# A change to a kernel

A Trainium2 kernel in Tile for eight cores. Each change is traced through the code before it is run; then its result is given, and at the end why.

## The inputs

From the reference program:

~~~python
kernel_name = 'mk_prb_d1_jaxref_r4_0041d0'
~~~

The reference program's inputs, by name, type and shape, before any split over the cores:

~~~text
L0_attn_x: bfloat16 [4, 2048, 256]
L0_attn_w_q: bfloat16 [256, 256]
L0_attn_w_k: bfloat16 [256, 256]
L0_attn_w_v: bfloat16 [256, 256]
L0_attn_w_o: bfloat16 [256, 256]
L0_ffn_weight: bfloat16 [256, 256]
L0_ffn_bias: bfloat16 [256]
L0_ffn_delta_w: bfloat16 [256, 8]
L0_ffn_delta_act: bfloat16 [1]
~~~

## The kernel

This version passes the check below.

~~~python
import math
import concourse.bass as bass
import concourse.tile as tile
from concourse import mybir
F32 = mybir.dt.float32
BF16 = mybir.dt.bfloat16
I16 = mybir.dt.int16
I32 = mybir.dt.int32
ALU = mybir.AluOpType
ACTF = mybir.ActivationFunctionType
AX = mybir.AxisListType
N_CORES = 8
HEADS, HD, D = 16, 16, 256
OWN = 1024
NKT = 16
NPAIR = 8
LN2 = math.log(2.0)
QSCALE = 0.25 * 128.0 / LN2
EXP_SCALE = LN2 / 128.0
MARGIN = 70.0
SHIFTS = (0, 43, 85)
Y_BIAS = 16045.7606
D_KTS = (1, 4, 7, 10, 13)
GROUPS5 = (((0, 2), 1), ((3, 5), 4), ((6, 8), 7), ((9, 11), 10), ((12, 14, 15), 13))
def input_shard_spec():
    return {"L0_attn_x": (("core_a", "core_b"), None, None)}
def kernel(tc, ins, outs):
    nc = tc.nc
    out = outs[0]
    xf = ins["L0_attn_x"][:, :, :].flatten_outer_dims()
    pid = nc.sync.partition_id()
    cst = tc.alloc_tile_pool(name="cst", bufs=1)
    wrk = tc.alloc_tile_pool(name="wrk", bufs=3)
    pp = tc.alloc_tile_pool(name="pp", bufs=11)
    pd = tc.alloc_tile_pool(name="pd", bufs=4)
    ps_a = tc.alloc_tile_pool(name="ps_a", bufs=2, space=bass.MemoryType.PSUM)
    ps_d = tc.alloc_tile_pool(name="ps_d", bufs=3, space=bass.MemoryType.PSUM)
    ps_o = tc.alloc_tile_pool(name="ps_o", bufs=1, space=bass.MemoryType.PSUM)
    pools = [ps_o, ps_d, ps_a, pd, pp, wrk, cst]
    nc.scalar.preload_act_table_set("natural_log_exp_and_others")
    def misc_ps(shape, dtype=F32):
        return ps_d.tile(shape, dtype, tag="d", name="misc")
    def big_ps(shape):
        return ps_a.tile(shape, F32, tag="a", name="big")
    x_sb = cst.tile([128, 16, D], BF16, name="x_sb")
    own0 = nc.sync.snap((pid % 2) * OWN)
    oth0 = nc.sync.snap(OWN - (pid % 2) * OWN)
    for g in range(4):
        base = own0 if g < 2 else oth0
        rows = xf[bass.ds(base + (g % 2) * 512, 512), :]
        nc.sync.dma_start(
            out=x_sb[:, g * 4 : g * 4 + 4, :],
            in_=rows.rearrange("(t p) d -> p t d", p=128),
        )
    wraw = {}
    for nm in ("w_k", "w_q", "w_v", "w_o"):
        t = cst.tile([128, 2, D], BF16, name=nm)
        nc.scalar.dma_start(out=t[:], in_=ins["L0_attn_" + nm][:, :].rearrange("(c p) i -> p c i", p=128))
        wraw[nm] = t
    wf_raw = cst.tile([128, 2, D], BF16, name="wf_raw")
    nc.gpsimd.dma_start(out=wf_raw[:], in_=ins["L0_ffn_weight"][:, :].rearrange("(c p) i -> p c i", p=128))
    dw = cst.tile([128, 2, 8], BF16, name="dw")
    nc.gpsimd.dma_start(out=dw[:], in_=ins["L0_ffn_delta_w"][:, :].rearrange("(c p) i -> p c i", p=128))
    bias_sb = cst.tile([1, D], BF16, name="bias_sb")
    nc.gpsimd.dma_start(out=bias_sb[:], in_=ins["L0_ffn_bias"][:].rearrange("(a i) -> a i", a=1))
    da = cst.tile([128, 1], BF16, name="da")
    nc.gpsimd.dma_start(out=da[:], in_=ins["L0_ffn_delta_act"][:].rearrange("(a i) -> a i", a=1).to_broadcast([128, 1]))
    ones_f = cst.tile([128, 128], F32, name="ones_f")
    nc.gpsimd.memset(ones_f[:], 1.0)
    id_f = cst.tile([128, 128], F32, name="id_f")
    nc.gpsimd.affine_select(out=id_f[:], in_=ones_f[:], compare_op=ALU.is_equal, fill=0.0, base=0,
                            pattern=[[-1, 128]], channel_multiplier=1)
    ident = cst.tile([128, 128], BF16, name="ident")
    nc.vector.tensor_copy(ident[:], id_f[:])
    eps_t = cst.tile([128, 1], F32, name="eps_t")
    nc.gpsimd.memset(eps_t[:], 1e-5)
    tiny_t = cst.tile([128, 1], F32, name="tiny_t")
    nc.gpsimd.memset(tiny_t[:], 1e-18)
    ones512 = cst.tile([128, 512], BF16, name="ones512")
    nc.gpsimd.memset(ones512[:], 1.0)
    e_k = cst.tile([128, 64], BF16, name="e_k")
    nc.gpsimd.memset(e_k[:], 0.0)
    nc.gpsimd.memset(e_k[0:1, 16:17], 1.0)
    nc.gpsimd.memset(e_k[0:1, 48:49], 1.0)
    sel = cst.tile([128, 2, 17], BF16, name="sel")
    for j in range(2):
        nc.vector.tensor_add(sel[:, j, :], ident[:, 32 * j : 32 * j + 17], ident[:, 64 + 32 * j : 64 + 32 * j + 17])
    v_sb = cst.tile([128, NKT, HEADS, 32], BF16, name="v_sb")
    nc.gpsimd.memset(v_sb[:], 1.0)
    wqt = cst.tile([128, 2, HEADS, 32], BF16, name="wqt")
    wkt = cst.tile([128, 2, HEADS, 32], BF16, name="wkt")
    nc.gpsimd.memset(wqt[:], 0.0)
    nc.gpsimd.memset(wkt[:], 0.0)
    cpl = cst.tile([128, 8, HEADS, 32], BF16, name="cpl")
    nc.gpsimd.memset(cpl[:], 0.0)
    mv = cst.tile([128, 16, 2], F32, name="mv")
    rstd = cst.tile([128, 16], F32, name="rstd")
    nbias = cst.tile([128, 16], F32, name="nbias")
    xt = cst.tile([128, 2, 2048], BF16, name="xt")
    def layernorm(g):
        for t in range(4 * g, 4 * g + 4):
            st = wrk.tile([128, 6], F32, tag="bn", name="st")
            nc.vector.bn_stats(st[:], x_sb[:, t, :])
            nc.vector.bn_aggr(mv[:, t, :], st[:])
        sl = slice(4 * g, 4 * g + 4)
        lnv = wrk.tile([128, 4], F32, tag="lnv", name="lnv")
        nc.scalar.activation(lnv[:], mv[:, sl, 1], ACTF.Ln, bias=eps_t[:])
        nc.scalar.activation(rstd[:, sl], lnv[:], ACTF.Exp, scale=-0.5)
        nc.vector.scalar_tensor_tensor(nbias[:, sl], mv[:, sl, 0], -1.0, rstd[:, sl], op0=ALU.mult, op1=ALU.mult)
        xn_bf = wrk.tile([128, 4, D], BF16, tag="xn", name="xn_bf", bufs=2)
        for t in range(4 * g, 4 * g + 4):
            nc.vector.tensor_scalar(xn_bf[:, t - 4 * g, :], x_sb[:, t, :], rstd[:, t : t + 1], nbias[:, t : t + 1],
                                    op0=ALU.mult, op1=ALU.add)
        for fc in range(2):
            tp = misc_ps([128, 512], BF16)
            for i in range(4):
                nc.tensor.transpose(tp[:, i * 128 : (i + 1) * 128],
                                    xn_bf[:, i, fc * 128 : (fc + 1) * 128], ident[:])
            nc.scalar.copy(xt[:, fc, g * 512 : (g + 1) * 512], tp[:])
    def transpose_w(src):
        tp = misc_ps([128, 2, D], BF16)
        for fc in range(2):
            for c in range(2):
                nc.tensor.transpose(tp[:, fc, c * 128 : (c + 1) * 128], src[:, c, fc * 128 : (fc + 1) * 128], ident[:])
        return tp
    def pad_heads(dst, tp):
        for fc in range(2):
            nc.vector.tensor_copy(dst[:, fc, :, 0:16], tp[:, fc, :].rearrange("p (h d) -> p h d", h=HEADS))
    pad_heads(wkt, transpose_w(wraw["w_k"]))
    pad_heads(wqt, transpose_w(wraw["w_q"]))
    def simple_t(nm):
        t = cst.tile([128, 2, D], BF16, name=nm + "t")
        nc.vector.tensor_copy(t[:], transpose_w(wraw[nm])[:])
        return t
    wqf = simple_t("w_q")
    wkf = simple_t("w_k")
    wvt = simple_t("w_v")
    for g in range(4):
        layernorm(g)
    k2 = cst.tile([128, HEADS, 16], F32, name="k2")
    q2 = cst.tile([128, 8, HEADS], F32, name="q2")
    def norms2(wt, t, dst):
        ps = misc_ps([128, D])
        for fc in range(2):
            nc.tensor.matmul(ps[:], lhsT=xt[:, fc, t * 128 : (t + 1) * 128], rhs=wt[:, fc, :], start=fc == 0, stop=fc == 1)
        sq = wrk.tile([128, D], F32, tag="sq", name="sq")
        nc.scalar.activation(sq[:], ps[:], ACTF.Square)
        nc.vector.tensor_reduce(dst, sq[:].rearrange("p (h d) -> p h d", h=HEADS), axis=AX.X, op=ALU.add)
    def shifts():
        kmx = cst.tile([128, HEADS], F32, name="kmx")
        nc.vector.tensor_reduce(kmx[:], k2[:], axis=AX.X, op=ALU.max)
        tp = misc_ps([16, 128])
        nc.tensor.transpose(tp[:], kmx[:], id_f[:])
        km1 = cst.tile([16, 1], F32, name="km1")
        nc.vector.tensor_reduce(km1[:], tp[:], axis=AX.X, op=ALU.max)
        kd = cst.tile([16, 16], F32, name="kd")
        nc.vector.tensor_scalar_mul(kd[:], id_f[0:16, 0:16], km1[:])
        kb = misc_ps([128, 16])
        nc.tensor.matmul(kb[:], lhsT=ones_f[0:16, :], rhs=kd[:], start=True, stop=True)
        lnk = cst.tile([128, HEADS], F32, name="lnk")
        nc.scalar.activation(lnk[:], kb[:], ACTF.Ln, bias=tiny_t[:])
        lnq = cst.tile([128, 8, HEADS], F32, name="lnq")
        nc.scalar.activation(lnq[:], q2[:], ACTF.Ln, bias=tiny_t[:])
        nc.vector.tensor_add(lnq[:], lnq[:], lnk[:].unsqueeze(1).to_broadcast([128, 8, HEADS]))
        nc.scalar.activation(lnq[:], lnq[:], ACTF.Exp, scale=0.5)
        nc.vector.tensor_scalar(cpl[:, :, :, 16], lnq[:], -1.0, 4.0 * MARGIN, op0=ALU.mult, op1=ALU.add)
    for t in range(16):
        norms2(wkf, t, k2[:, :, t])
        if t < 8:
            norms2(wqf, t, q2[:, t, :])
    qts, kts = [], []
    for p in range(NPAIR):
        qts.append(cst.tile([128, OWN], BF16, name=f"qt{p}"))
        kts.append(cst.tile([128, OWN], BF16, name=f"kt{p}"))
    xt_kt = xt[:].rearrange("p f (a b t) -> p f a b t", b=2, t=128)
    def proj_k(p):
        ps = big_ps([128, 2, 512])
        for m in range(2):
            for fc in range(2):
                for c in range(2):
                    nc.tensor.matmul(ps[64 * c : 64 * c + 64, m, :],
                                     lhsT=wkt[:, fc, 2 * p : 2 * p + 2, :].rearrange("p h d -> p (h d)"),
                                     rhs=xt_kt[:, fc, 4 * m : 4 * m + 4, c, :], start=fc == 0, stop=False)
            for c in range(2):
                nc.tensor.matmul(ps[64 * c : 64 * c + 64, m, :], lhsT=e_k[:], rhs=ones512[:], start=False, stop=True)
        nc.scalar.copy(kts[p][:], ps[:].rearrange("p a b -> p (a b)"))
    def proj_q(p, qb, eng):
        ps = misc_ps([128, 512])
        for fc in range(2):
            for c in range(2):
                o = ps[64 * c : 64 * c + 64, :]
                nc.tensor.matmul(o, lhsT=wqt[:, fc, 2 * p : 2 * p + 2, :].rearrange("p h d -> p (h d)"),
                                 rhs=xt[:, fc, qb * 512 : (qb + 1) * 512], start=fc == 0, stop=fc == 1)
            if fc == 1:
                continue
            for t in range(4):
                for c in range(2):
                    o = ps[64 * c : 64 * c + 64, :]
                    nc.tensor.matmul(o[:, t * 128 : (t + 1) * 128],
                                     lhsT=cpl[:, qb * 4 + t, 2 * p : 2 * p + 2, :].rearrange("p h d -> p (h d)"),
                                     rhs=ident[:], start=False, stop=False)
        dst = qts[p][:, qb * 512 : (qb + 1) * 512]
        if eng == "act":
            nc.scalar.mul(dst, ps[:], QSCALE)
        else:
            nc.vector.tensor_scalar_mul(dst, ps[:], QSCALE)
    def proj_v(k4):
        ps = big_ps([128, 4, D])
        for i in range(4):
            kt = 4 * k4 + i
            for fc in range(2):
                nc.tensor.matmul(ps[:, i, :], lhsT=xt[:, fc, kt * 128 : (kt + 1) * 128], rhs=wvt[:, fc, :],
                                 start=fc == 0, stop=fc == 1)
        src = ps[:].rearrange("p k (h d) -> p (k h) d", h=HEADS)
        dst = v_sb[:, 4 * k4 : 4 * k4 + 4, :, 0:16].rearrange("p k h d -> p (k h) d")
        nc.scalar.copy(dst, src)
    v_x = cst.tile([128, len(D_KTS), 2, HEADS, 32], BF16, name="v_x")
    def scaled_v(i):
        for z in range(2):
            nc.gpsimd.tensor_scalar(v_x[:, i, z, :, :], v_sb[:, D_KTS[i], :, :], 2.0 ** (-SHIFTS[z + 1] / 128.0), 0.0,
                                    op0=ALU.mult, op1=ALU.add)
    for k in range(4):
        proj_v(k)
    for i in range(len(D_KTS)):
        scaled_v(i)
    for p in range(NPAIR):
        proj_k(p)
    shifts()
    proj_q(0, 0, "dve")
    wot = simple_t("w_o")
    def fp4_quant(xs, dst_q, n):
        mg = wrk.tile([128, n], I32, tag="mg", name="mg", bufs=1)
        nc.vector.tensor_single_scalar(mg[:], xs.bitcast(I32), 0x7F800000, op=ALU.bitwise_and)
        mgf = wrk.tile([128, n], F32, tag="mgf", name="mgf", bufs=1)
        nc.vector.tensor_scalar(mgf[:], mg[:].bitcast(F32), 1.0, 1.5 * 2.0**22, op0=ALU.max, op1=ALU.mult)
        nc.gpsimd.tensor_add(xs, xs, mgf[:])
        nc.gpsimd.tensor_sub(dst_q, xs, mgf[:])
        yield
        yield
    def block_scale(src3, nb, scale_out, inv_out, fac):
        am = wrk.tile([128, nb], F32, tag="am", name="am")
        nc.vector.tensor_reduce(am[:], src3, axis=AX.X, op=ALU.max, apply_absolute_value=True)
        nc.vector.tensor_scalar_max(am[:], am[:], 1e-30)
        ei = wrk.tile([128, nb], I32, tag="ei", name="ei")
        nc.vector.tensor_single_scalar(ei[:], am[:].bitcast(I32), 0x7F800000, op=ALU.bitwise_and)
        nc.vector.tensor_scalar_mul(scale_out, ei[:].bitcast(F32), 0.25)
        sf = wrk.tile([128, nb], F32, tag="sf", name="sf")
        if fac is None:
            nc.vector.tensor_copy(sf[:], scale_out)
        elif fac.shape[-1] == 1:
            nc.vector.tensor_scalar_mul(sf[:], scale_out, fac)
        else:
            nc.vector.tensor_mul(sf[:], scale_out, fac)
        nc.vector.reciprocal(inv_out, sf[:])
        return sf
    def exp2_tanh(dst, src, n):
        a = wrk.tile([128, n], F32, tag="et", name="et")
        nc.scalar.activation(a[:], src, ACTF.Exp, scale=8.0)
        nc.vector.tensor_scalar_add(a[:], a[:], 1.0)
        nc.vector.reciprocal(a[:], a[:])
        nc.vector.tensor_scalar(a[:], a[:], -LN2, 0.5 * LN2, op0=ALU.mult, op1=ALU.add)
        nc.scalar.activation(dst, a[:], ACTF.Exp)
    fac_a = cst.tile([128, 1], F32, name="fac_a")
    exp2_tanh(fac_a[:], da[:], 1)
    fac_w = cst.tile([128, 16], F32, name="fac_w")
    exp2_tanh(fac_w[:], dw[:].rearrange("p c b -> p (c b)"), 16)
    wfq = cst.tile([128, 2, D], BF16, name="wfq")
    wft = cst.tile([128, 2, D], BF16, name="wft")
    def ffn_weight():
        n = 2 * D
        w32 = wrk.tile([128, n], F32, tag="xs", name="w32", bufs=2)
        src3 = wf_raw[:].rearrange("p c (b k) -> p (c b) k", k=32)
        sc = wrk.tile([128, 16], F32, tag="sc", name="sc")
        inv = wrk.tile([128, 16], F32, tag="inv", name="inv")
        sf = block_scale(src3, 16, sc[:], inv[:], fac_w[:])
        nc.vector.tensor_scalar_mul(sf[:], sf[:], fac_a[:])
        w3 = w32[:].rearrange("p (b k) -> p b k", k=32)
        nc.gpsimd.tensor_mul(w3, src3, inv[:].unsqueeze(2).to_broadcast([128, 16, 32]))
        nc.gpsimd.tensor_scalar(w32[:], w32[:], 6.0, -6.0, op0=ALU.min, op1=ALU.max)
        yield
        yield
        yield
        q = wrk.tile([128, n], F32, tag="q", name="q", bufs=2)
        yield from fp4_quant(w32[:], q[:], n)
        nc.gpsimd.tensor_mul(wfq[:].rearrange("p c (b k) -> p (c b) k", k=32), q[:].rearrange("p (b k) -> p b k", k=32),
                             sf[:].unsqueeze(2).to_broadcast([128, 16, 32]))
        yield
        yield
        yield
        nc.vector.tensor_copy(wft[:], transpose_w(wfq)[:])
        yield
    xq_t = cst.tile([128, 2, OWN], BF16, name="xq_t")
    def ffn_act(t2):
        n = 2 * D
        xs = wrk.tile([128, n], F32, tag="xs", name="xs", bufs=2)
        for i in range(2):
            t = 2 * t2 + i
            nc.gpsimd.tensor_scalar(xs[:, i * D : (i + 1) * D], x_sb[:, t, :], rstd[:, t : t + 1], nbias[:, t : t + 1],
                                    op0=ALU.mult, op1=ALU.add)
        yield
        x3 = xs[:].rearrange("p (b k) -> p b k", k=32)
        sc = wrk.tile([128, 16], F32, tag="sc", name="sc")
        inv = wrk.tile([128, 16], F32, tag="inv", name="inv")
        block_scale(x3, 16, sc[:], inv[:], fac_a[:])
        nc.gpsimd.tensor_mul(x3, x3, inv[:].unsqueeze(2).to_broadcast([128, 16, 32]))
        nc.gpsimd.tensor_scalar(xs[:], xs[:], 6.0, -6.0, op0=ALU.min, op1=ALU.max)
        yield
        yield
        yield
        q = wrk.tile([128, n], F32, tag="q", name="q", bufs=2)
        yield from fp4_quant(xs[:], q[:], n)
        xq = wrk.tile([128, n], BF16, tag="xq", name="xq", bufs=2)
        nc.gpsimd.tensor_mul(xq[:].rearrange("p (b k) -> p b k", k=32), q[:].rearrange("p (b k) -> p b k", k=32),
                             sc[:].unsqueeze(2).to_broadcast([128, 16, 32]))
        yield
        yield
        tp = misc_ps([128, 2, D], BF16)
        for fc in range(2):
            for i in range(2):
                nc.tensor.transpose(tp[:, fc, i * 128 : (i + 1) * 128],
                                    xq[:, i * D + fc * 128 : i * D + (fc + 1) * 128], ident[:])
        nc.vector.tensor_copy(xq_t[:, :, t2 * D : (t2 + 1) * D], tp[:])
        yield
    recips = cst.tile([128, 16, 4, 2], F32, name="recips")
    lsum = cst.tile([128, 16, 4, 2], F32, name="lsum")
    attn = [cst.tile([128, 4, D], BF16, name=f"attn{qb}") for qb in range(2)]
    def qk(ps_ap, qb, p, kt, j):
        c, i = kt % 2, kt // 2
        r = slice(64 * c + 32 * j, 64 * c + 32 * j + 32)
        nc.tensor.matmul(ps_ap, lhsT=kts[p][r, i * 128 : (i + 1) * 128],
                         rhs=qts[p][r, qb * 512 : (qb + 1) * 512], start=True, stop=True)
    class Group:
        def __init__(self, qb, p, akts, dkt, first, last):
            self.qb, self.p, self.akts, self.dkt, self.first, self.last = qb, p, akts, dkt, first, last
            self.pa, self.pd = [], None
    groups = []
    for b in range(16):
        gl = GROUPS5
        for gi, (ak, dk) in enumerate(gl):
            groups.append(Group(b // NPAIR, b % NPAIR, ak, dk, gi == 0, gi == len(gl) - 1))
    steps = [(g, a) for g in range(len(groups)) for a in range(len(groups[g].akts))]
    a_ps, d_ps = {}, {}
    o_tiles = {}
    def emit_qk_a(s):
        g, a = steps[s]
        G = groups[g]
        t = ps_a.tile([128, 2, 512], F32, tag="a", name="s_a")
        a_ps[s] = t
        for j in range(2):
            qk(t[:, j, :], G.qb, G.p, G.akts[a], j)
        if a < 2:
            t = ps_d.tile([128, 512], F32, tag="d", name="s_d")
            d_ps[s] = t
            qk(t[:], G.qb, G.p, G.dkt, a)
    def emit_exp(s):
        g, a = steps[s]
        G = groups[g]
        pt = pp.tile([128, 2, 512], BF16, tag="p", name="pt")
        nc.scalar.activation(pt[:], a_ps.pop(s)[:], ACTF.Exp, scale=EXP_SCALE)
        blk = G.qb * NPAIR + G.p
        pv_queue.append((s + 1, blk, v_sb[:, G.akts[a]], pt[:]))
        if a < 2:
            if a == 0:
                G.pd = [pd.tile([128, 2, 512], I16, tag=f"y{z}", name=f"y{z}") for z in range(3)]
            y = G.pd
            nc.vector.tensor_scalar(y[0][:, a, :], d_ps.pop(s)[:], Y_BIAS, 0.0, op0=ALU.add, op1=ALU.max)
            if a == 1:
                nc.vector.tensor_single_scalar(y[1][:], y[0][:], SHIFTS[1], op=ALU.add)
                nc.gpsimd.tensor_scalar(y[2][:], y[0][:], 1.0, float(SHIFTS[2]), op0=ALU.mult, op1=ALU.add)
                d = D_KTS.index(G.dkt)
                for z, lag in enumerate((1, 2, 4)):
                    v = v_sb[:, G.dkt] if z == 0 else v_x[:, d, z - 1]
                    pv_queue.append((s + lag, blk, v, y[z][:].bitcast(BF16)))
    pv_queue = []
    pv_state = {"blk": 0, "done": 0}
    def emit_pv(s):
        blk = pv_state["blk"]
        qb, p = blk // NPAIR, blk % NPAIR
        total = NKT + 2 * len(D_KTS)
        ready = [x for x in pv_queue if x[0] <= s and x[1] == blk]
        n = 4 if len(ready) >= 4 else 2
        if len(ready) < 2:
            return False
        if blk not in o_tiles:
            o_tiles[blk] = ps_o.tile([128, 512], F32, tag="o", name="o_acc")
        o = o_tiles[blk]
        for k, x in enumerate(ready[:n]):
            pv_queue.remove(x)
            c = k % 2
            for j in range(2):
                r = slice(32 * (2 * c + j), 32 * (2 * c + j) + 32)
                nc.tensor.matmul(o[r, :], lhsT=x[2][:, 2 * p + j, :], rhs=x[3][:, j, :],
                                 start=pv_state["done"] < 2, stop=pv_state["done"] >= total - 2)
            pv_state["done"] += 1
        if pv_state["done"] < total:
            return False
        pv_state["blk"], pv_state["done"] = blk + 1, 0
        return True
    def norm_copy(qb, p):
        o = o_tiles.pop(qb * NPAIR + p)
        osb = wrk.tile([128, 512], BF16, tag="osb", name="osb", bufs=2)
        nc.vector.tensor_copy(osb[:], o[:])
        return osb
    def norm_rest(qb, p, osb):
        nt = misc_ps([128, 4, 2, 17])
        for c in range(4):
            nc.tensor.matmul(nt[:, c, :, :].rearrange("p a b -> p (a b)"), lhsT=osb[:, c * 128 : (c + 1) * 128],
                             rhs=sel[:].rearrange("p a b -> p (a b)"), start=True, stop=True)
        rc = recips[:, qb * 8 + p, :, :]
        ls = lsum[:, qb * 8 + p, :, :]
        nc.vector.tensor_scalar_max(ls, nt[:, :, :, 16], 1e-36)
        nc.vector.reciprocal(rc, ls)
        nc.vector.tensor_mul(
            attn[qb][:, :, 2 * p * HD : (2 * p + 2) * HD].rearrange("p c (a b) -> p c a b", a=2),
            nt[:, :, :, 0:16], rc.unsqueeze(3).to_broadcast([128, 4, 2, 16]))
    every = [cst.tile([128, N_CORES, 4, D], BF16, name="every")] * 2
    mine = [cst.tile([128, 4, D], BF16, name=f"mine{qb}") for qb in range(2)]
    out_v = out[:, :, :].flatten_outer_dims().rearrange("(r q c p) d -> q p r c d", r=N_CORES, q=2, c=4, p=128)
    def out_tile(qb, c):
        tp = misc_ps([128, 2, 128], BF16)
        for fc in range(2):
            nc.tensor.transpose(tp[:, fc, :], attn[qb][:, c, fc * 128 : (fc + 1) * 128], ident[:])
        at = wrk.tile([128, 2, 128], BF16, tag="at", name="at")
        nc.vector.tensor_copy(at[:], tp[:])
        yield
        tok = slice((qb * 4 + c) * 128, (qb * 4 + c + 1) * 128)
        ps = misc_ps([128, D])
        for fc in range(2):
            nc.tensor.matmul(ps[:], lhsT=xq_t[:, fc, tok], rhs=wft[:, fc, :], start=fc == 0, stop=False)
        nc.tensor.matmul(ps[:], lhsT=ones512[0:1, 0:128], rhs=bias_sb[:], start=False, stop=False)
        for fc in range(2):
            nc.tensor.matmul(ps[:], lhsT=at[:, fc, :], rhs=wot[:, fc, :], start=False, stop=fc == 1)
        nc.vector.tensor_add(mine[qb][:, c, :], ps[:], x_sb[:, qb * 4 + c, :])
        yield
    def send(qb):
        with tc.collective(replica_groups=[list(range(N_CORES))], shared_outs=[every[qb][:]], sems=1) as cc:
            (recv,) = cc.sems
            inc = cc.remote_dma_broadcast_einops(
                every[qb][:].rearrange("p r c d -> p r (c d)"), mine[qb][:].rearrange("p c d -> p (c d)"),
                remote_sem=recv, repeat="R p f -> S p R f")
            cc.wait_inc(recv, inc, acquire=[every[qb][:]])
        for r in range(N_CORES):
            nc.sync.dma_start(out=out_v[qb][:, r, :, :], in_=every[qb][:, r, :, :])
    norm_done = [False]
    def side_work():
        yield from ffn_weight()
        for t2 in range(4):
            yield from ffn_act(t2)
        while not norm_done[0]:
            yield
        for c in range(4):
            yield from out_tile(0, c)
            yield
        send(0)
        while True:
            yield
    side = side_work()
    E = mybir.EngineType
    ns = len(steps)
    with tc.manual_schedule(engines={E.PE, E.Activation, E.DVE}):
        emit_qk_a(0)
        finished = None
        for s in range(ns + 8):
            if s + 1 < ns:
                emit_qk_a(s + 1)
            if s < ns:
                emit_exp(s)
            if finished is not None:
                blk, s0, osb = finished
                qb, p = blk // NPAIR, blk % NPAIR
                if s == s0 + 1:
                    finished = (blk, s0, norm_copy(qb, p))
                    continue
                if s == s0 + 3:
                    norm_rest(qb, p, osb)
                    norm_done[0] = blk >= NPAIR - 1
                    finished = None
            if emit_pv(s):
                finished = (pv_state["blk"] - 1, s, None)
            if s >= ns:
                continue
            g, a = steps[s]
            blk = groups[g].qb * NPAIR + groups[g].p
            if groups[g].first and a == 0 and blk < 15:
                proj_q((blk + 1) % NPAIR, (blk + 1) // NPAIR, "dve")
            elif finished is None:
                next(side)
        assert not pv_queue and finished is None
        for c in range(4):
            for _ in out_tile(1, c):
                pass
    send(1)
    for pl in pools:
        pl.release()
~~~

## The check

Each version is built for the chip and then run in the instruction-level simulator with its race detector on. The run must end, and the outputs must be finite and agree with the reference within bounds. A version can fail by a data race, a semaphore race, a deadlock, NaN or inf, wrong values, a read of memory that it has not written, or a refusal by the build. The simulator fills memory that was never written with NaN and refuses most reads of bytes that still belong to an earlier tile. Tile gives a tile its slot at its first write; tiles of one tag take their slots in the order in which the code first writes them, while other ready work may be reordered; a deadlock over slots is found when the kernel is built.

## Change 1, to the kernel above

~~~diff
--- before.py
+++ after.py
@@ -199,11 +199,13 @@
                     nc.tensor.matmul(o[:, t * 128 : (t + 1) * 128],
                                      lhsT=cpl[:, qb * 4 + t, 2 * p : 2 * p + 2, :].rearrange("p h d -> p (h d)"),
                                      rhs=ident[:], start=False, stop=False)
+            yield
         dst = qts[p][:, qb * 512 : (qb + 1) * 512]
         if eng == "act":
             nc.scalar.mul(dst, ps[:], QSCALE)
         else:
             nc.vector.tensor_scalar_mul(dst, ps[:], QSCALE)
+        yield
     def proj_v(k4):
         ps = big_ps([128, 4, D])
         for i in range(4):
@@ -226,7 +228,8 @@
     for p in range(NPAIR):
         proj_k(p)
     shifts()
-    proj_q(0, 0, "dve")
+    for _ in proj_q(0, 0, "dve"):
+        pass
     wot = simple_t("w_o")
     def fp4_quant(xs, dst_q, n):
         mg = wrk.tile([128, n], I32, tag="mg", name="mg", bufs=1)
@@ -378,8 +381,8 @@
         qb, p = blk // NPAIR, blk % NPAIR
         total = NKT + 2 * len(D_KTS)
         ready = [x for x in pv_queue if x[0] <= s and x[1] == blk]
-        n = 4 if len(ready) >= 4 else 2
-        if len(ready) < 2:
+        n = min(len(ready) // 2 * 2, 4)
+        if n < min(4, total - pv_state["done"]):
             return False
         if blk not in o_tiles:
             o_tiles[blk] = ps_o.tile([128, 512], F32, tag="o", name="o_acc")
@@ -459,6 +462,7 @@
     ns = len(steps)
     with tc.manual_schedule(engines={E.PE, E.Activation, E.DVE}):
         emit_qk_a(0)
+        proj = None
         finished = None
         for s in range(ns + 8):
             if s + 1 < ns:
@@ -475,6 +479,7 @@
                     norm_rest(qb, p, osb)
                     norm_done[0] = blk >= NPAIR - 1
                     finished = None
+            before = len(pv_queue)
             if emit_pv(s):
                 finished = (pv_state["blk"] - 1, s, None)
             if s >= ns:
@@ -482,7 +487,10 @@
             g, a = steps[s]
             blk = groups[g].qb * NPAIR + groups[g].p
             if groups[g].first and a == 0 and blk < 15:
-                proj_q((blk + 1) % NPAIR, (blk + 1) // NPAIR, "dve")
+                proj = proj_q((blk + 1) % NPAIR, (blk + 1) // NPAIR, "dve")
+            if proj is not None and len(pv_queue) == before:
+                if next(proj, "end") == "end":
+                    proj = None
             elif finished is None:
                 next(side)
         assert not pv_queue and finished is None
~~~

### Trace

1. Hunks in order.
 - `proj_q` becomes a generator with `yield` after the `fc == 0` body and another after the copy to `qts`. It touches a `ps_d` tag "d" bank and `qts[p]`.
 - The prologue call is drained by `for _ in proj_q(0, 0, "dve")`.
 - `emit_pv` now takes 4 items, or fewer only at a block's end. It touches bank "o" and the lifetimes of `pt` and `y` tiles.
 - `proj = None` is set up before the loop.
 - `before = len(pv_queue)` is recorded before `emit_pv`.
 - The loop creates the generator on a block's first step and advances it only when no PV was emitted. `next(side)` becomes the `elif` of that test.

2. Generator stages. For `fc == 0` the two half matmuls and the 8 `cpl` matmuls are emitted, then `yield`. For `fc == 1` the line `continue` skips that `yield`, so the same call goes on to the DVE copy and the last `yield`. Two `next` calls emit everything and a third returns "end". A plain `yield` gives None, which differs from "end". The prologue loop exhausts all of it, so `qts[0]` columns 0-511 are written before `emit_qk_a(0)`.

3. Does the second `next` always come before the next block's scores? `GROUPS5` has 2+2+2+2+3 = 11 steps per block. Step l of block b is s = 11b + l. The next block's first score is emitted at the top of iteration l = 10, so the copy must be emitted by l = 9. This depends on which iterations emit no PV.

4. PV arrivals by local time. A items are ready at 1..11; y0 at 2,4,6,8,10; y1 at 3,5,7,9,11; y2 at 5,7,9,11,13. Cumulative counts at times 1..13 are 1, 3, 5, 7, 10, 12, 15, 17, 20, 22, 25, 25, 26. The total agrees with `NKT + 2 * len(D_KTS)` = 26.
 Block 0: l3 takes 4, l5 takes 4, l6 takes 4 (12 done), l7 has 3 and none go, l8 and l9 take 4 each (20), l10 has 2 and none, l11 takes 4 (24), l12 has 1 and none, l13 takes the last 2.
 The last batch passes because `min(4, total - pv_state["done"])` is 2. The block finishes at l13, which is l2 of the next block.

5. Middle blocks. At l2 the previous block finishes, at l3 `norm_copy` and `continue` run. At l4 there are 7 ready and 4 go; l5 has 6, l6 has 4, l7 has 3 and none go, l8 has 5, l9 has 4, l10 has 2 and none. From l11 on it matches block 0, so the pattern is stable for blocks 1 to 15.

6. Projection timing. Block 0 calls it at l0, l1 and l2. In blocks 1-14, l0 is the previous block's l11, which emits PV; l1 is its l12, idle, so stage one runs. l2 emits PV, l3 continues, l4-l6 emit PV, l7 is idle, so stage two and the copy run. l10 is idle and gives "end". The copy at l7 precedes the scores at l10, and `proj` is None before the next creation at l0. Step 3's question closes.

7. The projection tile is now open from l1 to l7. Does it lose its accumulation or its bank? The Trainium skill's PSUM page says that `first_mm` clears bits only in its own bank and quadrants; the intervening matmuls go to other live tiles, each a separate bank, so bits and data survive to `fc == 1`. The `start=fc == 0` matmul covers all 512 columns of each 64-row half before the `cpl` matmuls add to them.

8. Can tag "d" with `bufs=3` deadlock? In iteration l, `emit_qk_a(s + 1)` needs a bank while `s_d` of s and the projection are live: three. `emit_exp(s)` then emits the DVE read of `s_d(s)`, so `nt` (l5) or a side tile makes a third again beside `s_d(s+1)` and the projection. Every `nt`, `tp` or side `ps` has its readers emitted before its next yield or return, hence ahead of the next allocation in DVE order. Thus each PE first write waits only on reads earlier in the manual order. Slots come from a free pool, so a long-lived tile does not block the other two from being reused. The peak is exactly 3, and it closes.

9. PSUM banks in all: `ps_a` 2 x 2, `ps_d` 3, `ps_o` 1 = 8, unchanged.

10. Later PV and tag "p" (11 slots). In middle blocks l4 takes A0, A1, y0, y1 of group 0; l5 takes y2, A2, A3, y0; l6 takes y1, A4, A5, y0. A10 goes at l13. The longest stay is about 4 steps for A0, against 11 slots.
 Tag "y2", 4 slots: at l9 the tiles of groups 2, 3 and 4 are live; at l12 group 4 and the next group 0. At most three, so `emit_exp` never waits on a PV emitted after a dependent score.

11. PV flags and rows. `c = k % 2` with n always 4 or 2 keeps the halves balanced. Items with done 0 and 1 use start, one per half; items 24 and 25 use stop in the final pair. Every quadrant gets start once and stop once. `ps_o` has one slot; the next block's first PV comes at l4, after `norm_copy` was emitted at l3. Sound.

12. Does `side` still get far enough? Its FFN part yields 9 + 4 x 9 = 45 times. Block 0 gives 8 calls (l3-l10). Blocks 1-14 give calls at l0, l5, l6, l8, l9: 5 each. Before block 8's l5 there are 8 + 35 + 1 = 44. At that l5 `norm_rest` of block 7 sets `norm_done`, so the wait ends there or soon after. Call 46 begins `out_tile(0, 0)`; 12 yields later, about call 58, `send(0)` is emitted, in block 10. Blocks 11-15 leave ample room. `wft` and all of `xq_t` are emitted before the closing `out_tile(1, c)`.

13. The end. Block 14 builds `proj` for block 15 and ends it at l10; block 15 builds none. Block 15's last PV is at s = 165 + 13 = 178, `norm_copy` at 179, `norm_rest` at 181, and the loop runs to 183 (`ns` = 176). The assertion holds.

14. Do delayed writes to `qts` overlap readers? Block b+1 writes `qts[(b+1) % 8]` columns of its own `qb`; block b reads `qts[b % 8]`. These are distinct, and Tile tracks the dependency of the later score reads.

15. Weighing. No fault was met. The riskiest new access is the projection bank held from l1 to l7 in a three-slot tag; it closes on the `s_d(s)` read in `emit_exp(s)` coming before any fourth tile, and the copy lands at l7, ahead of `emit_qk_a` at l10. The forecast is a pass.

Verdict before the run: it passes the check (chance of passing: 87 in 100).

### Result

The version passed the check.

## Why change 1 passed

A near version read memory that it had not written, or went out of bounds:

~~~text
concourse.bass_interp.WorkerFailure: Worker process crashed during simulation: 2 (exit code 1), 3 (exit code 1), 4 (exit code 1), 5 (exit code 1), 6 (exit code 1), 7 (exit code 1), 8 (exit code 1)
Worker 2 raised RuntimeError: Attempt to read data for sbuf tensor xq_t_716 (id: 113) accessed memory that's uninitialized
(The other workers' errors are in this exception's `raised`, and on stderr.)
~~~

From that version to this one:

~~~diff
--- before.py
+++ after.py
@@ -489,9 +489,8 @@
             if groups[g].first and a == 0 and blk < 15:
                 proj = proj_q((blk + 1) % NPAIR, (blk + 1) // NPAIR, "dve")
-            if len(pv_queue) < before or finished is not None:
-                continue
-            if proj is not None and next(proj, "end") == "end":
-                proj = None
-            if proj is None:
+            if proj is not None and len(pv_queue) == before:
+                if next(proj, "end") == "end":
+                    proj = None
+            elif finished is None:
                 next(side)
         assert not pv_queue and finished is None
~~~

The pass rests on a count of generator advances, read from the code. `side_work()` needs 45 advances to write all of `wft` and `xq_t`, and the closing `out_tile(1, c)` reads `xq_t` columns 512 to 1023. Now that `proj_q` takes three advances in each of blocks 0 to 14, the side work's share of the steps can run short.

The line `elif finished is None:` protects it. Side work also advances on steps that emit PV matmuls, giving 8 calls in block 0 and 5 in each of blocks 1 to 14. Call 45 comes at local step 5 of block 8.

The near version's `if len(pv_queue) < before or finished is not None:` with `continue` barred side work from every PV step, and `if proj is None:` barred it while a projection was open. Its count is 4 calls in block 0, one in each of blocks 1 to 14 (the step where `next(proj, "end")` ends), and 3 in block 15: 21 in all. That covers nine yields of `ffn_weight()`, nine of `ffn_act(0)` and three of `ffn_act(1)`, so only columns 0 to 255 were written. The message names `xq_t` as uninitialized; the only read of it in the code is the matmul with `lhsT=xq_t[:, fc, tok]`, which 21 calls of `next(side)` leave to the closing `out_tile(1, c)`.

On a chip. No chip run of this version is shown, and a pass in the simulator leaves that open.

The trace in hindsight. The forecast was right. Step 12 decided it: 45 yields against 8 + 35 + 1 calls before block 8's local step 5, with `send(0)` at call 58 in block 10; all recount. Step 6 also holds: the copy to `qts` falls at local step 7, before the scores at 10. The result settles step 8's doubt for the build and simulator: three slots of tag "d" suffice with the projection tile held across steps. Step 15 ranked that tile as riskiest, though the near version broke at step 12's count.

To carry over. When a helper called in one piece becomes a generator sharing loop steps with another generator, count both generators' advances over all blocks and compare each with the yields needed before its results are read.
